# A change to a kernel

A Trainium2 kernel in raw Bass. Each change is traced through the code before it is run; then its result is given, and at the end why.

## The inputs

The reference program's inputs, by name, type and shape:

~~~text
x: float32 [4, 512, 512]
ctx_2048: float32 [4, 512, 512]
g_xattn: float32 [2]
g_ffn: float32 [2]
L0_xattn_w: float32 [512]
L0_xattn_u: float32 [512]
L0_ffn_w1: float32 [2048, 512]
L0_ffn_w2: float32 [2048, 512]
L0_ffn_w3: float32 [512, 2048]
L1_xattn_wq: float32 [512, 512]
L1_xattn_bq: float32 [512]
L1_xattn_wkv: float32 [1024, 512]
L1_xattn_bkv: float32 [1024]
L1_xattn_wp: float32 [512, 512]
L1_xattn_bp: float32 [512]
L1_ffn_gamma: float32 [512]
L1_ffn_W: float32 [512, 512]
~~~

## The kernel

This version passes the check below. Parts that the changes do not touch are left out, as marked.

~~~python
from contextlib import ExitStack
import concourse.bass as bass
from concourse import mybir
F32 = mybir.dt.float32
F16 = mybir.dt.float16
ALU = mybir.AluOpType
ACT = mybir.ActivationFunctionType
AX = mybir.AxisListType
P = 128
BATCH, SEQ, D = 4, 512, 512
TOK = BATCH * SEQ // P
TB = SEQ // P
DB = D // P
FF = 2048
FB = FF // P
FC = FF // 512
GS = 64
NG = 512 // GS
# ... lines 19 to 21 left out
RND = 12582912.0
# ... lines 23 to 25 left out
def up_to(eng, sem, value):
    if isinstance(value, int) and value <= 0:
        return
    eng.wait_ge(sem, value)
# ... lines 30 to 32 left out
    def link(self, ins):
        ins.then_inc(self.sem, 1)
        self.n += 1
        self.eng.wait_ge(self.sem, self.base + self.n)
    def turn(self, per_turn, k):
        self.before, self.per_turn = self.base + self.n, per_turn
# ... lines 39 to 42 left out
def flamingo_kernel(nc, x, ctx_2048, g_xattn, g_ffn, w, u, w1, w2, w3, wq, bq, wkv, bkv, wp, bp, gamma, wl, out):
    stack = ExitStack()
    with stack:
# ... lines 46 to 58 left out
        X = sb("X", [P, TOK, D], F32)
# ... lines 60 to 66 left out
        bp_all = sb("bp_all", [P, D], F32)
# ... lines 68 to 78 left out
        SA, C2, EPSH, C3, WS, LSC, TMPS = (ffs[:, n:n + 1] for n in range(8, 15))
# ... lines 80 to 100 left out
        def part(count, dt, pat=None, **kw):
            n16 = count * (2 if dt == F32 else 1)
            a = B[:, used[0]:used[0] + n16]
            used[0] += n16
            assert used[0] <= NB, used[0]
            if dt == F32:
                a = a.bitcast(F32)
            return a.rearrange(pat, **kw) if pat else a
# ... lines 109 to 115 left out
        wst = [part(3 * 512, F32, "p (w d) -> p w d", w=3) for _ in range(2)]
# ... lines 117 to 119 left out
        ER, FT, EV, SUMW, SUMV, IOTA, UE0, UEV = (T32[:, n, :] for n in range(2, 10))
        UE = [UE0, part(512, F32)]
        YT = part(512, F32)
        JUNK = part(512, F32)
        KF = part(512, F32)
        KHL = [part(2 * 512, F16, "p (h s) -> p h s", h=2) for _ in range(2)]
        VO = [part(512, F32) for _ in range(2)]
        ints = [XN[:, 0:2, :].rearrange("p t d -> p (t d)").bitcast(F16).rearrange("p (k d) -> p k d", k=DB),
                XN[:, 2:4, :].rearrange("p t d -> p (t d)").bitcast(F16).rearrange("p (k d) -> p k d", k=DB),
                CH]
        wl_raw = VT
        used[0] = 0
        PXN, PT, PD = part(512, F32), part(512, F32), part(512, F32)
# ... lines 133 to 139 stand in the diff
        HT = [part(1024, F16, "p (n t) -> p n t", t=P) for _ in range(FC)]
        gsm = part(64, F32, "p (n g) -> p n g", g=NG)
        at = used[0]
        KS = A[:, 0:8192].rearrange("p (h s) -> p h s", h=HEADS)
        QS = A[:, 8192:16384].rearrange("p (h s) -> p h s", h=HEADS)
        PR = [A[:, 16384 + 1024 * n:16384 + 1024 * (n + 1)].bitcast(F32) for n in range(8)]
        QALL = part(2 * DB * TOK * P, F16, "p (h k s) -> p h k s", h=2, k=DB)
        LX, LI = part(D, F32), part(D, F16)
        LT = part(D, F16, "p (k t) -> p k t", k=DB)
        SXB, DIAG = part(P, F32), part(P, F32)
        QF, QB = part(D, F32, "p (k t) -> p k t", k=DB), part(D, F32, "p (k t) -> p k t", k=DB)
        QM, QSC, QR = part(4, F32), part(4, F32), part(4, F32)
        VB = part(TB * D, F32, "p (t d) -> p t d", t=TB)
# ... lines 153 to 159 left out
        OM, OSC, OR, OST = (part(TOK, F32) for _ in range(4))
        used[0] = 0
        OALL = part(TOK * D, F32, "p (t d) -> p t d", t=TOK)
        ACC = [part(SEQ, F32) for _ in range(HG)]
# ... lines 164 to 173 left out
        bank = [stack.enter_context(nc.psum_tensor(f"bank{n}", [P, 512], F32)) for n in range(8)]
# ... lines 175 to 179 left out
        dve_step, act_step, pool_step = sem("dve_step"), sem("act_step"), sem("pool_step")
# ... lines 181 to 197 left out
        a_ps, b_ps, silu_done, h_done, t_done, u_done = sem("a_ps"), sem("b_ps"), sem("silu_done"), sem("h_done"), sem("t_done"), sem("u_done")
        d_done, hi_done, lo_done = sem("d_done"), sem("hi_done"), sem("lo_done")
        hT_in, xT_in = [sem(f"hT_in{j}") for j in range(FC)], [sem(f"xT_in{a}") for a in range(2)]
        down_ps, down_read, ff_done = sem("down_ps"), sem("down_read"), sem("ff_done")
        area_free = sem("area_free")
        st3, rstd3, qs3, rnd3, li3, diag3 = sem("st3"), sem("rstd3"), sem("qs3"), sem("rnd3"), sem("li3"), sem("diag3")
# ... lines 204 to 208 left out
        acc_done, sum_ps, x_biased = sem("acc_done"), sem("sum_ps"), sem("x_biased")
# ... lines 210 to 236 left out
        def there(u):
            return not isinstance(u, int) or u >= 0
# ... lines 239 to 246 left out
        def _(sp):
            for to, frm in ((vrows[0:4, :], by_block(w)), (vrows[4:8, :], by_block(u)), (vrows[8:12, :], by_block(bq)),
                            (vrows[12:16, :], by_block(bkv[0:D])),
                            (TG[:, 0:2], on_all(g_xattn, 2)), (TG[:, 2:4], on_all(g_ffn, 2)),
                            (bv_all[:, :], on_all(bkv[D:2 * D], D)), (bp_all[:, :], on_all(bp, D)),
# ... lines 252 to 254 left out
            sp.dma_start(X[:, 0:TB, :], x_rows[:, 0:TB, :]).then_inc(x_in[0], 16)
# ... lines 256 to 259 left out
            for b in range(1, BATCH):
                sp.dma_start(X[:, TB * b:TB * b + TB, :], x_rows[:, TB * b:TB * b + TB, :]).then_inc(x_in[b], 16)
# ... lines 262 to 298 left out
            def turn_x(i, a):
                sp.wait_ge(xhi, i + 1)
                sp.wait_ge(xlo, i + 1)
                up_to(sp, b_ps, FC * (i - 1))
                sp.dma_start_transpose(XQT[a], PHL.rearrange("p h d -> p (h d)")).then_inc(xT_in[a], 16)
            def turn_h(i, j):
                sp.wait_ge(hi_done, FC * i + j + 1)
                sp.wait_ge(lo_done, FC * i + j + 1)
                up_to(sp, down_ps, FC * i + j - 3)
# ... lines 308 to 310 left out
            for i in range(TOK):
                for j in range(FC):
# ... lines 313 to 315 left out
            sp.wait_ge(b_ps, FC * TOK)
            def load_kv(b, g, first):
                if not first:
# ... lines 319 to 325 left out
            def load_q(b, g):
# ... lines 327 to 329 left out
                for slot, part_ in ((0, 0), (1, 1), (2, 0)):
                    for j in range(HG):
                        sp.dma_start(QS[DH * slot:DH * slot + DH, HG * g + j, :],
                                     QALL[DH * j:DH * j + DH, part_, g, bass.ds(b * SEQ, SEQ)]
# ... lines 334 to 342 left out
            def feed(b, first, last):
                for g in range(DB):
                    at_b, at_g = (b, DB - 1) if g == 0 else (b + 1, g - 1)
                    if not (first and g == 0 or last and g > 0):
# ... lines 347 to 351 left out
            def store(s, live):
                if live(s - LAG):
                    u = s - LAG
                    sp.wait_ge(z_added, u + 1)
                    sp.dma_start(out_rows[:, bass.ds(u * 2, 2), :], X[:, bass.ds(u * 2, 2), :]).then_inc(out_done, 16)
# ... lines 357 to 359 left out
        def _(pool):
# ... lines 361 to 372 left out
            for b in range(BATCH):
                cols = slice(TB * b, TB * b + TB)
                pool.wait_ge(stats_ready, b + 1)
                step.link(nc.gpsimd.tensor_scalar(rs[:, cols], mv[:, cols, 1], 1.0, LN_EPS, ALU.mult, ALU.add))
                step.link(nc.gpsimd.tensor_tensor(rs[:, cols], rs[:, cols], half[:, cols], ALU.pow))
                step.link(nc.gpsimd.tensor_tensor(shift[:, cols], mv[:, cols, 0], rs[:, cols], ALU.mult))
                nc.gpsimd.tensor_scalar(shift[:, cols], shift[:, cols], -1.0, 0.0, ALU.mult, ALU.add).then_inc(rstd_ready, 1)
            pool.wait_ge(vec_act, 2)
            def low_context(b, k):
# ... lines 382 to 386 left out
                nc.gpsimd.tensor_tensor(CL[:, k, :], VT[:, k, :], CH[:, k, :], ALU.subtract).then_inc(ctx_lo, 1)
# ... lines 388 to 398 left out
            def mix(b, first, last):
                for k in range(DB):
# ... lines 401 to 415 left out
                    nc.gpsimd.tensor_tensor(KHL[k % 2][:, 1, :], KF, KHL[k % 2][:, 0, :],
                                            ALU.subtract).then_inc(key_lo, 1)
# ... lines 418 to 427 left out
            def prep(i):
                pool.wait_ge(st2, i + 1)
                step.link(nc.gpsimd.tensor_tensor(rs1[:, 0:1], mv1[:, 0, 1:2], eps[:, 0:1], ALU.add))
                step.link(nc.gpsimd.tensor_tensor(rs1[:, 0:1], rs1[:, 0:1], half[:, 0:1], ALU.pow))
                step.link(nc.gpsimd.tensor_tensor(nm1[:, 0:1], mv1[:, 0, 0:1], rs1[:, 0:1], ALU.mult))
                nc.gpsimd.tensor_tensor(sh1[:, 0:1], held[:, 1:2], nm1[:, 0:1], ALU.subtract).then_inc(rstd2, 1)
            def prep_lo(i):
                pool.wait_ge(xhl, i + 1)
                pool.wait_ge(xhi, i + 1)
                nc.gpsimd.tensor_tensor(PHL[:, 1, :], PD, PHL[:, 0, :], ALU.subtract).then_inc(xlo, 1)
            def lo_part(i, j):
                c = FC * i + j
                pool.wait_ge(d_done, c + 1)
                pool.wait_ge(hi_done, c + 1)
                up_to(pool, hT_in[j], i * 16)
                nc.gpsimd.tensor_tensor(HLb[j][:, 1, :], Db[j % 2], HLb[j][:, 0, :], ALU.subtract).then_inc(lo_done, 1)
            def q_rstd(u):
                pool.wait_ge(st3, u + 1)
                step.link(nc.gpsimd.tensor_tensor(rs1[:, 1:2], mv1[:, 1, 1:2], eps[:, 0:1], ALU.add))
                step.link(nc.gpsimd.tensor_tensor(rs1[:, 1:2], rs1[:, 1:2], half[:, 0:1], ALU.pow))
                step.link(nc.gpsimd.tensor_tensor(nm1[:, 1:2], mv1[:, 1, 0:1], rs1[:, 1:2], ALU.mult))
                nc.gpsimd.tensor_tensor(sh1[:, 1:2], held[:, 1:2], nm1[:, 1:2], ALU.subtract).then_inc(rstd3, 1)
            def q_diag(u):
# ... lines 451 to 460 stand in the diff
                cols = bass.ds(u * P, P)
                nc.gpsimd.tensor_tensor(QALL[:, 1, :, cols], QB, QALL[:, 0, :, cols], ALU.subtract).then_inc(q_lo, 1)
            prep(0)
            prep(1)
            prep_lo(0)
            def tiles(k, last):
                for a in range(2):
# ... lines 468 to 486 stand in the diff
                step.turn(12, k - 2)
# ... lines 488 to 507 stand in the diff
                    for t in (1, 2):
                        for j in range(HG):
                            pool.wait_ge(exp_done, n * 16 + HG * t + j + 1)
                            if t == 1:
                                up_to(pool, sum_ps, n)
                            else:
# ... lines 514 to 520 stand in the diff
                    nc.gpsimd.tensor_tensor(FR, FV, half[:, 0:2], ALU.pow).then_inc(f_ready, 1)
                if live(s - 1):
                    u = s - 1
                    pool.wait_ge(ro_ready, u + 1)
                    on_both = lambda v: v[:, :].rearrange("p (a d) -> p a d", a=1).to_broadcast([P, 2, D])
                    nc.gpsimd.tensor_tensor(RO, RO, on_both(swp_all), ALU.mult).then_inc(ro_scaled, 1)
                    pool.wait_ge(ro_scaled, u + 1)
                    nc.gpsimd.tensor_tensor(held[:, 0:1], held[:, 1:2], held[:, 1:2], ALU.add)
                    rows = X[:, bass.ds(u * 2, 2), :]
                    nc.gpsimd.tensor_tensor(rows, rows, RO, ALU.add).then_inc(x3_ready, 1)
            pipeline(pool, out_step)
        @block.scalar
        def _(act):
            step = Chain(act, act_step)
            act.wait_ge(wkv_in, 16)
            nc.scalar.activation(wkv_hi, wkv_raw, ACT.Copy, scale=WUP).then_inc(wkv_hi_done, 1)
# ... lines 537 to 558 left out
            def normed(b):
                act.wait_ge(rstd_ready, BATCH)
                up_to(act, kT_ps, DB * b)
                for t in range(TB):
                    i = b * TB + t
                    last_ = nc.scalar.activation(XN[:, t, :], X[:, bass.ds(i, 1), :].rearrange("p a d -> p (a d)"),
                                                 ACT.Identity, bias=shift[:, bass.ds(i, 1)], scale=rs[:, bass.ds(i, 1)])
# ... lines 566 to 572 left out
            def weights_out(b, k):
                s = b * DB + k
                act.wait_ge(wT_ps, s + 1)
                rows = bass.ds(s * P, P)
                nc.scalar.copy(W1T[:, :, rows], bank16[4][:, 0:512].rearrange("p (k r) -> p k r", k=DB))
                nc.scalar.copy(W2T[:, :, rows], bank16[4][:, 512:1024].rearrange("p (k r) -> p k r", k=DB))
                nc.scalar.copy(W3T[:, DB * k:DB * k + DB, bass.ds(b * P, P)],
                               bank16[5][:, 0:512].rearrange("p (k r) -> p k r", k=DB)).then_inc(wT_out, 1)
            def mix(b, first, last):
                for k in range(DB):
# ... lines 583 to 591 left out
                    if not (first and k == 0):
# ... lines 593 to 595 left out
                    nc.scalar.activation(KF, bank[6][:, :], ACT.Identity, bias=BK[:, k:k + 1],
# ... lines 597 to 608 left out
                    for n in range(3):
                        ins = nc.scalar.activation(JUNK, wst[k % 2][:, n, :], ACT.Abs,
                                                   accum_out=absw[:, n, bass.ds(s, 1)])
# ... lines 612 to 627 left out
            row = lambda i: X[:, bass.ds(i, 1), :].rearrange("p a d -> p (a d)")
            def prep_norm(i):
                act.wait_ge(rstd2, i + 1)
                up_to(act, xt_done, i)
                nc.scalar.activation(PXN, row(i), ACT.Identity, bias=sh1[:, 0:1], scale=rs1[:, 0:1]).then_inc(pxn_done, 1)
            def prep_round(i):
                act.wait_ge(xt_done, i + 1)
                nc.scalar.activation(PT, PT, ACT.Copy, bias=RND).then_inc(xu_done, 1)
            def prep_hi(i):
                act.wait_ge(xhl, i + 1)
                nc.scalar.copy(PHL[:, 0, :], PD).then_inc(xhi, 1)
            def silu(c, q):
                act.wait_ge(a_ps, c + 1)
                up_to(act, h_done, c - 1)
# ... lines 642 to 648 stand in the diff
                nc.scalar.copy(HLb[j][:, 0, :], Db[j % 2]).then_inc(hi_done, 1)
            def q_norm(u):
                act.wait_ge(rstd3, u + 1)
                up_to(act, li3, u)
                nc.scalar.activation(LX, row(u), ACT.Identity, bias=sh1[:, 1:2], scale=rs1[:, 1:2]).then_inc(lx_done, 1)
            def q_round(u):
                act.wait_ge(qs3, u + 1)
                nc.scalar.activation(LX, LX, ACT.Copy, bias=RND, scale=QR[:, 0:1]).then_inc(rnd3, 1)
            def q_operands(u):
                act.wait_ge(sx_ps, u + 1)
                up_to(act, qp_ps, u)
                up_to(act, qf_ready, u)
                nc.scalar.copy(LT.rearrange("p k t -> p (k t)"), bank16[4][:, 0:D])
                nc.scalar.copy(SXB, bank[4][:, D // 2:D // 2 + P]).then_inc(lt_out, 1)
            def q_bias(u):
                act.wait_ge(qf_ready, u + 1)
                up_to(act, q_lo, u)
                for k in range(DB):
                    last_ = nc.scalar.activation(QB[:, k, :], QF[:, k, :], ACT.Identity, bias=BQ[:, k:k + 1],
                                                 scale=SWQP[:, k:k + 1])
                last_.then_inc(qb_ready, 1)
                act.wait_ge(qb_ready, u + 1)
                nc.scalar.copy(QALL[:, 0, :, bass.ds(u * P, P)], QB).then_inc(q_hi, 1)
            prep_norm(0)
# ... lines 673 to 718 stand in the diff
            def c_out(b, g):
                n = b * DB + g
                act.wait_ge(c_ps, n + 1)
                up_to(act, c_in, n * 32)
                nc.scalar.copy(CT[0:8, :], bank16[4][0:8, 0:512]).then_inc(ct_ready, 1)
            def ot_out(b, g):
                n = b * DB + g
                act.wait_ge(pv_tile, n * TB + TB)
                up_to(act, o_ps, n)
                nc.scalar.copy(OT, bank[6][:, :]).then_inc(ot_ready, 1)
            def attend(b, first, last):
                for g in range(DB):
                    n = b * DB + g
                    for t in range(TB):
                        if t == 0 and not (first and g == 0):
# ... lines 734 to 748 left out
            def out_step(s, live):
                if live(s):
                    for t in range(2):
                        row = OALL[:, bass.ds(s * 2 + t, 1), :].rearrange("p a d -> p (a d)")
                        last = nc.scalar.activation(row, row, ACT.Copy, bias=RND, scale=OR[:, bass.ds(s * 2 + t, 1)])
                    last.then_inc(o_rounded, 1)
                if live(s - 1):
                    act.wait_ge(w_ps, s)
                    up_to(act, x3_ready, s - 1)
                    for t in range(2):
                        last = nc.scalar.activation(RO[:, t, :], bank[t][:, :], ACT.Copy,
                                                    scale=OST[:, bass.ds((s - 1) * 2 + t, 1)])
# ... lines 761 to 769 left out
                if live(s - 2):
                    act.wait_ge(zs_ready, s - 1)
                    for t in range(2):
                        last = nc.scalar.activation(Z[:, t, :], Z[:, t, :], ACT.Copy, bias=RND, scale=ZR[:, t:t + 1])
# ... lines 774 to 777 left out
        def _(pe):
# ... lines 779 to 782 left out
            for g, (src, _, n) in enumerate(T_GROUPS):
# ... lines 784 to 793 left out
                rows = src.rearrange("p (t k d) -> p t k d", k=DB, d=P)
                for t in range(2):
                    for k in range(DB):
                        last = turn(bank16[g % 4][:, (DB * t + k) * P:(DB * t + k + 1) * P], rows[:, 2 * n + t, k, :],
# ... lines 798 to 835 left out
            def mix(b, first, last):
                for k in range(DB):
# ... lines 838 to 842 left out
                    if k == 0 and not first:
# ... lines 844 to 867 left out
                            last_ = turn(bank16[4 + q // 8][:, q % 8 * P:q % 8 * P + P], wsg[:, n, j * P:j * P + P],
                                         id16[:, :])
                    last_.then_inc(wT_ps, 1)
            context_turn(0)
            key_turn(0, 0)
            batches(pe, mix)
            y_turn(DB * BATCH - 1)
            pe.wait_ge(means_in, 1)
            mm(bank[7][:, 0:3], ones[:, :], PART[:, 0:3], start=True, stop=True).then_inc(means_ps, 1)
            pe.wait_ge(ff_scales, 1)
            def up(i, j, k, a, c):
                if j == 0:
                    x_turned(pe, k, a)
# ... lines 881 to 889 stand in the diff
                    last.then_inc(ready, 1)
            def down(i, j, q):
                pe.wait_ge(hT_in[j], (i + 1) * 16)
                if j == 0:
                    up_to(pe, down_read, i - 1)
                for m in range(2 * DB):
                    last = mm(bank[5 + q][:, :], HT[j][:, m, :], W3T[:, DB * j + m % DB, :],
                              start=(j == 0 and m == 0), stop=(j == FC - 1 and m == 2 * DB - 1))
                last.then_inc(down_ps, 1)
            def q_turn(u):
                pe.wait_ge(li3, u + 1)
                up_to(pe, lt_out, u)
                for k in range(DB):
                    turn(bank16[4][:, k * P:k * P + P], LI[:, k * P:k * P + P], id16[:, :])
                pe.wait_ge(diag3, u + 1)
                mm(bank[4][:, D // 2:D // 2 + P], ones[:, :], DIAG, start=True, stop=True).then_inc(sx_ps, 1)
            def q_project(u):
                pe.wait_ge(lt_out, u + 1)
                up_to(pe, qf_ready, u)
                for k in range(DB):
                    for j in range(DB):
                        last_ = mm(bank[7][:, k * P:k * P + P], WQT[:, j, k * P:k * P + P], LT[:, j, :],
                                   start=(j == 0), stop=(j == DB - 1))
                last_.then_inc(qp_ps, 1)
            def tiles(k, first, last):
                for a in range(2):
# ... lines 916 to 925 stand in the diff
            tiles(1, False, False)
# ... lines 927 to 941 stand in the diff
                if n == 0:
                    pe.wait_ge(kv_in[g], b * 64 + 64)
                    pe.wait_ge(q_in[g], b * 192 + 192)
                up_to(pe, row_max, (b * DB + g) * 16 + n - 1)
                mm(bank[n % 2][:, :], QS[0:96, HG * g + j, t * P:t * P + P], KS[0:96, HG * g + j, :],
                   start=True, stop=True).then_inc(row_ps, 1)
            def c_turn(b, g):
                n = b * DB + g
                pe.wait_ge(c_parts, n + 1)
                up_to(pe, den_ready, n - 1)
                for t in range(TB):
                    last_ = turn(bank16[4][0:8, t * P:t * P + P], NHL[:, t, :, :].rearrange("p h j -> p (h j)"), id16[:, :])
# ... lines 954 to 997 left out
            def attend(b, first, last):
                for g in range(DB):
                    opening, closing = first and g == 0, last and g == DB - 1
                    n = 0
                    for t in range(TB):
                        j = 0
                        for what in ORDER[t].split():
                            if what == "r":
                                if not closing:
                                    rows(*following(b, g), n)
# ... lines 1008 to 1019 left out
            pe.wait_ge(down_read, TOK)
            pe.wait_ge(h_done, FC * TOK)
            pe.wait_ge(qf_ready, TOK)
            for n in range(16):
                rows(0, 0, n)
# ... lines 1025 to 1066 left out
        def _(dve):
            step = Chain(dve, dve_step)
            link = step.link
            ts, tt, stt = nc.vector.tensor_scalar, nc.vector.tensor_tensor, nc.vector.scalar_tensor_tensor
            reduce, recip = nc.vector.tensor_reduce, nc.vector.reciprocal
# ... lines 1072 to 1075 left out
            link(tt(UP, U_, NWP, ALU.subtract))
# ... lines 1077 to 1079 left out
            def stats(i):
                nc.vector.bn_stats(st[:, bass.ds(i, 1), :], X[:, bass.ds(i, 1), :])
            dve.wait_ge(wkv_hi_done, 1)
            stt(wkv_lo, wkv_raw, WUP, wkv_hi, ALU.mult, ALU.subtract).then_inc(wkv_lo_done, 1)
            for b in range(1):
                dve.wait_ge(x_in[b], 16)
                for t in range(TB):
                    last = nc.vector.bn_stats(st[:, TB * b + t, :], X[:, TB * b + t, :])
# ... lines 1088 to 1097 left out
            reduce(ABSM[:, 0:4], wq_raw, AX.X, ALU.max, apply_absolute_value=True)
            link(reduce(ABSM[:, 4:8], wp_raw, AX.X, ALU.max, apply_absolute_value=True))
            link(ts(SWQP, ABSM, 1.0 / 127.0, 1e-8, ALU.mult, ALU.max))
            link(recip(RWQP, SWQP))
            for n, raw in enumerate((wq_raw, wp_raw)):
                for k in range(DB):
                    last = ts(raw[:, k, :], raw[:, k, :], RWQP[:, 4 * n + k:4 * n + k + 1], RND, ALU.mult, ALU.add)
                link(last)
                ts(ints[n], raw, RND, 127.0, ALU.subtract, ALU.min).then_inc(ints_done, 1)
# ... lines 1107 to 1109 left out
            link(ts(LSC, bank[6][:, 0:1], 1.0 / (D * D), 1e-5, ALU.mult, ALU.add))
            link(recip(WS, LSC))
            dve.wait_ge(wl_sum, 1)
            link(ts(wl_raw, wl_raw, WS, RND, ALU.mult, ALU.add))
            link(ts(wl_raw, wl_raw, RND, -1.0, ALU.subtract, ALU.max))
# ... lines 1115 to 1120 left out
            for b in range(1, BATCH):
                dve.wait_ge(x_in[b], 16)
                for t in range(TB):
                    last = nc.vector.bn_stats(st[:, TB * b + t, :], X[:, TB * b + t, :])
# ... lines 1125 to 1134 left out
            def residual(b, k):
                dve.wait_ge(yT_ps, b * DB + k + 1)
                rows = X[:, bass.ds(b * TB, TB), k * P:k * P + P]
                stt(rows, bank[3][:, :].rearrange("p (t c) -> p t c", t=TB), TG[:, 0:1], rows,
                    ALU.mult, ALU.add).then_inc(mixed, 1)
            def mix(b, first, last):
                for k in range(DB):
# ... lines 1142 to 1145 left out
                    tt(EV, E[k % 2], VT[:, k, :], ALU.mult).then_inc(ev_ready, 1)
                    nc.vector.tensor_tensor_scan(SUMW, DEC[:, k:k + 1].to_broadcast([P, SEQ]), E[k % 2], 0.0,
                                                 ALU.mult, ALU.add)
                    dve.wait_ge(ev_ready, s + 1)
                    nc.vector.tensor_tensor_scan(SUMV, DEC[:, k:k + 1].to_broadcast([P, SEQ]), EV, 0.0,
                                                 ALU.mult, ALU.add).then_inc(scans_done, 1)
                    dve.wait_ge(scans_done, s + 1)
                    dve.wait_ge(ue_ready, s + 1)
                    stt(UE[k % 2][:, 1:SEQ], SUMW[:, 0:SEQ - 1], US[:, k:k + 1], UE[k % 2][:, 1:SEQ], ALU.mult, ALU.add)
                    dve.wait_ge(uev_ready, s + 1)
                    stt(UEV[:, 1:SEQ], SUMV[:, 0:SEQ - 1], US[:, k:k + 1], UEV[:, 1:SEQ], ALU.mult, ALU.add)
# ... lines 1157 to 1159 left out
                    if not (first and k == 0):
                        residual(*preceding(b, k))
# ... lines 1162 to 1166 left out
                    stt(VO[k % 2], bank[7][:, :], 1.0 / WUP, bv_all[:, :], ALU.mult, ALU.add).then_inc(val_sb, 1)
# ... lines 1168 to 1173 left out
            residual(BATCH - 1, DB - 1)
            link(tt(bp_all[:, :], bp_all[:, :], TG[:, 1:2].to_broadcast([P, D]), ALU.mult))
            dve.wait_ge(abs_done, DB * BATCH)
            reduce(PART[:, 0:3], absw[:, :, :], AX.X, ALU.add).then_inc(means_in, 1)
            dve.wait_ge(means_ps, 1)
            link(ts(MEAN[:, 0:3], bank[7][:, 0:3], 1.0 / (FF * D), 1e-30, ALU.mult, ALU.max))
            link(tt(C3, MEAN[:, 0:1], MEAN[:, 1:2], ALU.mult))
# ... lines 1181 to 1183 left out
            link(tt(C3, TMPS, MEAN[:, 2:3], ALU.mult))
            link(tt(C3, C3, TG[:, 2:3], ALU.mult))
            link(ts(TMPS, MEAN[:, 0:1], 8.0 * XUP, None, ALU.mult))
            link(recip(C2, TMPS))
# ... lines 1188 to 1195 left out
            ts(TMPS, MEAN[:, 0:1], 1.0, None, ALU.mult).then_inc(ff_scales, 1)
            dve.wait_ge(ff_scales, 1)
            grouped = lambda a: a.rearrange("p (g e) -> p g e", g=NG)
            spread = lambda n: gsm[:, n, :].rearrange("p (g e) -> p g e", e=1).to_broadcast([P, NG, GS])
            def prep_stats(i):
                nc.vector.memset(held[:, 3:4], 0.0)
                link(nc.vector.bn_stats(st1[:, 0, :], X[:, bass.ds(i, 1), :].rearrange("p a d -> p (a d)")))
                nc.vector.memset(held[:, 2:3], 0.0)
                nc.vector.bn_aggr(mv1[:, 0, :], st1[:, 0, :]).then_inc(st2, 1)
            def prep_max(i):
                dve.wait_ge(pxn_done, i + 1)
                link(reduce(gsm[:, 4, :], grouped(PXN), AX.X, ALU.max, apply_absolute_value=True))
# ... lines 1208 to 1231 stand in the diff
                else:
                    dve.wait_ge(down_ps, (i + 1) * FC)
                rows = X[:, bass.ds(i, 1), :].rearrange("p a d -> p (a d)")
                stt(rows, bank[5 + q][:, :], C3, rows, ALU.mult, ALU.add).then_inc(down_read, 1)
            def q_stats(u):
                nc.vector.memset(held[:, 3:4], 0.0)
                link(nc.vector.bn_stats(st1[:, 1, :], X[:, bass.ds(u, 1), :].rearrange("p a d -> p (a d)")))
                nc.vector.memset(held[:, 2:3], 0.0)
                nc.vector.bn_aggr(mv1[:, 1, :], st1[:, 1, :]).then_inc(st3, 1)
            def q_max(u):
                dve.wait_ge(lx_done, u + 1)
                up_to(dve, diag3, u)
                link(reduce(QM[:, 0:1], LX, AX.X, ALU.max, apply_absolute_value=True))
                link(ts(QSC[:, 0:1], QM[:, 0:1], 1.0 / 127.0, 1e-8, ALU.mult, ALU.max))
                recip(QR[:, 0:1], QSC[:, 0:1]).then_inc(qs3, 1)
            def q_ints(u):
                dve.wait_ge(rnd3, u + 1)
                up_to(dve, sx_ps, u)
                ts(LI, LX, RND, 127.0, ALU.subtract, ALU.min).then_inc(li3, 1)
            def q_full(u):
                dve.wait_ge(qp_ps, u + 1)
                up_to(dve, q_hi, u)
                tt(QF, bank[7][:, :].rearrange("p (k t) -> p k t", k=DB),
# ... lines 1255 to 1289 stand in the diff
                step.turn(38, k - 2)
# ... lines 1291 to 1311 stand in the diff
            def maxima(b, g, n):
                r = (b * DB + g) * 16 + n
                j, t = n // TB, n % TB
                dve.wait_ge(row_ps, r + 1)
                reduce(NMX[:, t, j:j + 1], bank[n % 2][:, :], AX.X, ALU.max, negate=True).then_inc(row_max, 1)
            def max_parts(b, g):
                dve.wait_ge(row_max, (b * DB + g) * 16 + 16)
                up_to(dve, c_ps, b * DB + g)
                link(nc.vector.tensor_copy(NHL[:, :, 0, :], NMX))
                tt(NHL[:, :, 1, :], NMX, NHL[:, :, 0, :], ALU.subtract).then_inc(c_parts, 1)
            def sums_out(b, g):
                n = b * DB + g
                dve.wait_ge(sum_ps, n + 1)
# ... lines 1325 to 1331 left out
            def normalize(b, g):
# ... lines 1333 to 1335 left out
                tt(OALL[:, bass.ds(b * TB, TB), g * P:g * P + P].rearrange("p t (j e) -> p t j e", j=HG),
# ... lines 1337 to 1339 left out
            def attend(b, first, last):
                for g in range(DB):
                    opening, closing = first and g == 0, last and g == DB - 1
# ... lines 1343 to 1353 left out
                    if not first:
# ... lines 1355 to 1357 left out
                        reduce(OM[:, bass.ds(i, 1)], OALL[:, bass.ds(i, 1), :], AX.X, ALU.max, apply_absolute_value=True)
# ... lines 1359 to 1371 left out
            link(reduce(OM[:, TOK - TB:TOK], OALL[:, TOK - TB:TOK, :], AX.X, ALU.max, apply_absolute_value=True))
# ... lines 1373 to 1375 left out
            pair = lambda a, u: a[:, bass.ds(u * 2, 2), :]
            row = lambda u, t: flat(X[:, bass.ds(u * 2 + t, 1), :])
            def o_ints(u):
                dve.wait_ge(o_rounded, u + 1)
                up_to(dve, oi_ps, u)
                ts(OI, pair(OALL, u), RND, 127.0, ALU.subtract, ALU.min).then_inc(oi_ready, 1)
            def z_stats(u):
# ... lines 1383 to 1391 left out
                ts(FV, mv1[:, 0:2, 1], 1.0 + 1e-6, 1e-6 * LN_EPS, ALU.mult, ALU.add).then_inc(st4, 1)
            def z_scales(u):
                dve.wait_ge(f_ready, u + 1)
                up_to(dve, zi_ready, u)
                for t in range(2):
                    last_ = stt(Z[:, t, :], row(u, t), mv1[:, t, 0:1], gam_all[:, :], ALU.subtract, ALU.mult)
                link(last_)
                link(reduce(ZM, Z, AX.X, ALU.max, apply_absolute_value=True))
                link(tt(ZAM, ZM, FR, ALU.mult))
                link(ts(ZAM, ZAM, 1e-5, None, ALU.add))
                link(recip(ZR, ZAM))
                stt(ZR, ZR, 127.0, FR, ALU.mult, ALU.mult).then_inc(zs_ready, 1)
            def z_ints(u):
                dve.wait_ge(z_rounded, u + 1)
                up_to(dve, zi_ps, u)
                ts(ZI, Z, RND, 127.0, ALU.subtract, ALU.min).then_inc(zi_ready, 1)
            def z_add(u):
                dve.wait_ge(z_ps, u + 1)
                for t in range(2):
                    last_ = stt(row(u, t), bank[2 + t][:, :], ZSC[:, t:t + 1], row(u, t), ALU.mult, ALU.add)
# ... lines 1412 to 1452 left out
~~~

## The check

Each version is built for the chip and then run in the instruction-level simulator with its race detector on. The run must end, and the outputs must be finite and agree with the reference within bounds. A version can fail by a data race, a semaphore race, a deadlock, NaN or inf, wrong values, a read of memory that it has not written, or a refusal by the build. The simulator fills memory that was never written with NaN and refuses most reads of bytes that still belong to an earlier tile. The race detector takes semaphore waits and drains, with what follows from them, as order. Queue order serves between TensorE's matmuls and transposes, except in the row-tile case below; on another engine it does not order a compute instruction's write after an earlier compute instruction's read, whatever the distance. It also counts as data races, when nothing orders them, two engines on one PSUM bank and 32-partition quadrant, reads included; two matmuls from different row tiles of one tiling mode into one bank and quadrant; and two Pool instructions in which different Q7 cores both read or both write the same 16 partitions, the cores being counted from each operand's start partition. A wait on an engine's compute instruction covers its earlier compute instructions. Most reads of SBUF or PSUM bytes last written under another tensor's name are refused, padding included.

## Change 1, to the kernel above

~~~diff
--- before.py
+++ after.py
@@ -133,7 +133,6 @@
         PHL = part(1024, F16, "p (h d) -> p h d", h=2)
         XQT = [part(1024, F16, "p (n t) -> p n t", t=P) for _ in range(2)]
         SAb = [part(512, F32) for _ in range(2)]
-        Hb = [part(512, F32) for _ in range(2)]
         Tb = [part(512, F32) for _ in range(2)]
         Db = [part(512, F32) for _ in range(2)]
         HLb = [part(1024, F16, "p (h d) -> p h d", h=2) for _ in range(FC)]
@@ -451,10 +450,6 @@
                 pool.wait_ge(qs3, u + 1)
                 up_to(pool, sx_ps, u)
                 nc.gpsimd.tensor_tensor(DIAG, id32[:, :], QSC[:, 0:1].to_broadcast([P, P]), ALU.mult).then_inc(diag3, 1)
-            def x_bias(u):
-                pool.wait_ge(qs3, u + 1)
-                rows = X[:, bass.ds(u, 1), :].rearrange("p a d -> p (a d)")
-                nc.gpsimd.tensor_tensor(rows, rows, bp_all[:, :], ALU.add).then_inc(x_biased, 1)
             def q_low(u):
                 pool.wait_ge(q_hi, u + 1)
                 nc.gpsimd.tensor_tensor(held[:, 0:1], held[:, 1:2], held[:, 1:2], ALU.add)
@@ -468,19 +463,17 @@
                     i = 2 * k + a
                     for j in range(FC):
                         if j == 0 and there(i - 3):
-                            x_bias(i - 3)
-                        if j == 0 and there(i - 2):
-                            q_rstd(i - 2)
+                            q_diag(i - 3)
                         if j == 1 and not (last and a == 1):
                             x_turned(pool, k, a)
                             prep_lo(i + 1)
                         if j == 1 and not last:
                             prep(i + 2)
-                        if j == 3 and there(i - 2):
-                            q_diag(i - 2)
+                        if j == 2 and there(i - 2):
+                            q_rstd(i - 2)
+                        if j == 2 and there(i - 4):
+                            q_low(i - 4)
                         lo_part(i, j)
-                        if j == 3 and there(i - 3):
-                            q_low(i - 3)
             tiles(0, False)
             tiles(1, False)
             with pool.Fori(2, TOK // 2 - 1) as k:
@@ -488,20 +481,18 @@
                 tiles(k, False)
             step.turns_over(TOK // 2 - 3)
             tiles(TOK // 2 - 1, True)
+            q_diag(TOK - 3)
             q_rstd(TOK - 2)
-            x_bias(TOK - 3)
-            q_low(TOK - 3)
+            q_low(TOK - 4)
             q_diag(TOK - 2)
             q_rstd(TOK - 1)
-            x_bias(TOK - 2)
+            q_low(TOK - 3)
+            q_diag(TOK - 1)
             q_low(TOK - 2)
-            q_diag(TOK - 1)
-            x_bias(TOK - 1)
             q_low(TOK - 1)
             pool.wait_ge(q_lo, TOK)
             nc.gpsimd.memset(KS[96:98, :, :], 1.0).then_inc(ks_ones, 1)
             pool.wait_ge(ks_ones, 1)
-            pool.wait_ge(x_biased, TOK)
             def add_weights(b, first, last):
                 for g in range(DB):
                     n = b * DB + g
@@ -514,7 +505,10 @@
                                 pool.wait_ge(acc_done, n * 8 + j + 1)
                             nc.gpsimd.tensor_tensor(ACC[j], PR[j] if t == 1 else ACC[j], PR[(HG * t + j) % 8],
                                                     ALU.add).then_inc(acc_done, 1)
+                    rows = X[:, bass.ds(n, 1), :].rearrange("p a d -> p (a d)")
+                    nc.gpsimd.tensor_tensor(rows, rows, bp_all[:, :], ALU.add).then_inc(x_biased, 1)
             batches(pool, add_weights)
+            pool.wait_ge(x_biased, TOK)
             def out_step(s, live):
                 if live(s - 2):
                     pool.wait_ge(st4, s - 1)
@@ -642,7 +636,8 @@
                 nc.scalar.activation(SAb[q], bank[q][:, :], ACT.Silu, scale=SA).then_inc(silu_done, 1)
             def round_up(c, q):
                 act.wait_ge(t_done, c + 1)
-                nc.scalar.activation(Tb[q], Tb[q], ACT.Copy, bias=RND).then_inc(u_done, 1)
+                act.wait_ge(silu_done, c + 1)
+                nc.scalar.activation(bank[q][:, :], Tb[q], ACT.Copy, bias=RND).then_inc(u_done, 1)
             def high(i, j):
                 act.wait_ge(d_done, FC * i + j + 1)
                 up_to(act, hT_in[j], i * 16)
@@ -673,46 +668,47 @@
             prep_round(0)
             prep_hi(0)
             prep_norm(1)
-            def tiles(k, first, last):
+            silu(0, 0)
+            def tiles(k, last):
                 for a in range(2):
                     i = 2 * k + a
                     more = not (last and a == 1)
                     for j in range(FC):
                         c = FC * i + j
-                        n = FC * a + j
-                        silu(c, j % 2)
+                        if j == 0 and there(i - 3):
+                            q_round(i - 3)
                         if more and j == 0:
                             prep_round(i + 1)
                         if more and j == 1:
                             x_turned(act, k, a)
                             prep_hi(i + 1)
-                        if j == 3 and there(i - 2):
-                            q_round(i - 2)
-                        if not (first and n < 1):
-                            high(*((i, j - 1) if j else (i - 1, FC - 1)))
-                        round_up(c, j % 2)
-                        if j == 1 and there(i - 3):
-                            q_operands(i - 3)
-                        if j == 1 and there(i - 2):
-                            q_norm(i - 2)
+                        if j == 1 and there(i - 4):
+                            q_bias(i - 4)
                         if j == 2 and not last:
                             prep_norm(i + 2)
+                        if j == 3 and there(i - 2):
+                            q_norm(i - 2)
                         if j == 3 and there(i - 3):
-                            q_bias(i - 3)
-            tiles(0, True, False)
-            tiles(1, False, False)
+                            q_operands(i - 3)
+                        round_up(c, j % 2)
+                        if more or j < FC - 1:
+                            silu(c + 1, (j + 1) % 2)
+                        high(i, j)
+            tiles(0, False)
+            tiles(1, False)
             with act.Fori(2, TOK // 2 - 1) as k:
-                tiles(k, False, False)
-            tiles(TOK // 2 - 1, False, True)
-            high(TOK - 1, FC - 1)
+                tiles(k, False)
+            tiles(TOK // 2 - 1, True)
+            q_round(TOK - 3)
+            q_bias(TOK - 4)
+            q_norm(TOK - 2)
             q_operands(TOK - 3)
-            q_norm(TOK - 2)
+            q_round(TOK - 2)
+            q_norm(TOK - 1)
             q_bias(TOK - 3)
-            q_round(TOK - 2)
             q_operands(TOK - 2)
-            q_norm(TOK - 1)
+            q_round(TOK - 1)
             q_bias(TOK - 2)
-            q_round(TOK - 1)
             q_operands(TOK - 1)
             q_bias(TOK - 1)
             act.wait_ge(area_free, 1)
@@ -881,9 +877,9 @@
                 q = j % 2
                 for n, (wt, ready) in enumerate(((W1T, a_ps), (W2T, b_ps))):
                     if n == 0:
-                        up_to(pe, silu_done, c - 1)
+                        up_to(pe, d_done, c - 1)
                     else:
-                        up_to(pe, h_done, c - 1)
+                        up_to(pe, t_done, c - 1)
                     for m in range(2 * DB):
                         last = mm(bank[2 * n + q][:, :], XQT[a][:, m, :], wt[:, m % DB, j * 512:j * 512 + 512],
                                   start=(m == 0), stop=(m == 2 * DB - 1))
@@ -916,10 +912,10 @@
                     i = 2 * k + a
                     for j in range(FC):
                         up(i, j, k, a, FC * i + j)
-                        if j == 1 and there(i - 3):
+                        if j == 0 and there(i - 4):
+                            q_project(i - 4)
+                        if j == 2 and there(i - 3):
                             q_turn(i - 3)
-                        if j == 2 and there(i - 3):
-                            q_project(i - 3)
                         if not (first and a == 0):
                             down(i - 1, j, 1 - a)
             tiles(0, True, False)
@@ -927,15 +923,17 @@
             with pe.Fori(2, TOK // 2 - 1) as k:
                 tiles(k, False, False)
             tiles(TOK // 2 - 1, False, True)
+            q_project(TOK - 4)
             down(TOK - 1, 0, 1)
+            down(TOK - 1, 1, 1)
             q_turn(TOK - 3)
-            down(TOK - 1, 1, 1)
+            down(TOK - 1, 2, 1)
+            down(TOK - 1, 3, 1)
             q_project(TOK - 3)
-            for j in range(2, FC):
-                down(TOK - 1, j, 1)
-            for u in (TOK - 2, TOK - 1):
-                q_turn(u)
-                q_project(u)
+            q_turn(TOK - 2)
+            q_project(TOK - 2)
+            q_turn(TOK - 1)
+            q_project(TOK - 1)
             pe.wait_ge(area_free, 1)
             def rows(b, g, n):
                 j, t = n // TB, n % TB
@@ -1208,24 +1206,27 @@
                 link(ts(gsm[:, 5, :], gsm[:, 4, :], 1.0 / 127.0, LN_EPS / 127.0, ALU.mult, ALU.max))
                 link(recip(gsm[:, 6, :], gsm[:, 5, :]))
                 ts(gsm[:, 7, :], gsm[:, 5, :], XUP, None, ALU.mult)
+            def prep_quant(i):
                 tt(grouped(PT), grouped(PXN), spread(6), ALU.mult).then_inc(xt_done, 1)
             def prep_scaled(i):
                 dve.wait_ge(xu_done, i + 1)
                 up_to(dve, xlo, i)
                 stt(grouped(PD), grouped(PT), RND, spread(7), ALU.subtract, ALU.mult).then_inc(xhl, 1)
             def hidden(c, q):
+                H = bank[2 + q][:, :]
                 dve.wait_ge(b_ps, c + 1)
                 dve.wait_ge(silu_done, c + 1)
-                stt(Hb[q], bank[2 + q][:, :], C2, SAb[q], ALU.mult, ALU.mult).then_inc(h_done, 1)
+                up_to(dve, d_done, c)
+                stt(H, H, C2, SAb[q], ALU.mult, ALU.mult).then_inc(h_done, 1)
                 dve.wait_ge(h_done, c + 1)
-                link(reduce(gsm[:, 0, :], grouped(Hb[q]), AX.X, ALU.max, apply_absolute_value=True))
+                link(reduce(gsm[:, 0, :], grouped(H), AX.X, ALU.max, apply_absolute_value=True))
                 link(ts(gsm[:, 1, :], gsm[:, 0, :], 1.0 / 127.0, EPSH, ALU.mult, ALU.max))
                 link(recip(gsm[:, 2, :], gsm[:, 1, :]))
-                tt(grouped(Tb[q]), grouped(Hb[q]), spread(2), ALU.mult).then_inc(t_done, 1)
+                tt(grouped(Tb[q]), grouped(H), spread(2), ALU.mult).then_inc(t_done, 1)
             def scaled(c, q):
                 dve.wait_ge(u_done, c + 1)
                 up_to(dve, lo_done, c - 1)
-                stt(grouped(Db[q]), grouped(Tb[q]), RND, spread(1), ALU.subtract, ALU.mult).then_inc(d_done, 1)
+                stt(grouped(Db[q]), grouped(bank[q][:, :]), RND, spread(1), ALU.subtract, ALU.mult).then_inc(d_done, 1)
             def residual(i, q):
                 if isinstance(i, int):
                     dve.wait_ge(down_ps, FC * (i + 1))
@@ -1255,35 +1256,36 @@
                    SXB.rearrange("p (a t) -> p a t", a=1).to_broadcast([P, DB, P]), ALU.mult).then_inc(qf_ready, 1)
             prep_stats(0)
             prep_max(0)
+            prep_quant(0)
             prep_stats(1)
             prep_scaled(0)
             prep_max(1)
+            prep_quant(1)
             def tiles(k, first, last):
                 for a in range(2):
                     i = 2 * k + a
                     for j in range(FC):
                         c = FC * i + j
-                        n = FC * a + j
-                        if j == 0 and not first:
-                            residual(i - 2, a)
-                        if not (first and n < 1):
-                            scaled(c - 1, (j + 1) % 2)
-                            dve.wait_ge(d_done, c)
                         hidden(c, j % 2)
                         if j == 0 and not (last and a == 1):
                             prep_scaled(i + 1)
-                        if j == 0 and there(i - 2):
+                        if j == 1 and not first:
+                            residual(i - 2, a)
+                        if j == 2 and there(i - 4):
+                            q_full(i - 4)
+                        if j == 3 and not last:
+                            prep_quant(i + 2)
+                        scaled(c, j % 2)
+                        if j == 0 and not last:
+                            prep_stats(i + 2)
+                        if j == 0 and there(i - 3):
+                            q_ints(i - 3)
+                        if j == 1 and there(i - 2):
                             q_stats(i - 2)
-                        if j == 1 and not last:
-                            prep_stats(i + 2)
-                        if j == 2 and there(i - 3):
-                            q_full(i - 3)
-                        if j == 2 and there(i - 2):
-                            q_max(i - 2)
-                        if j == 3 and not last:
+                        if j == 2 and not last:
                             prep_max(i + 2)
                         if j == 3 and there(i - 2):
-                            q_ints(i - 2)
+                            q_max(i - 2)
             tiles(0, True, False)
             tiles(1, False, False)
             with dve.Fori(2, TOK // 2 - 1) as k:
@@ -1291,21 +1293,21 @@
                 tiles(k, False, False)
             step.turns_over(TOK // 2 - 3)
             tiles(TOK // 2 - 1, False, True)
-            C = FC * TOK
-            scaled(C - 1, 1)
             residual(TOK - 2, 0)
             dve.wait_ge(down_read, TOK - 1)
             q_stats(TOK - 2)
-            q_full(TOK - 3)
+            q_ints(TOK - 3)
+            q_full(TOK - 4)
             q_max(TOK - 2)
-            q_ints(TOK - 2)
             residual(TOK - 1, 1)
             dve.wait_ge(down_read, TOK)
             q_stats(TOK - 1)
+            q_full(TOK - 3)
+            q_ints(TOK - 2)
             link(ts(LSC, LSC, 1.0 / 127.0, None, ALU.mult))
             ts(LSC, LSC, TG[:, 3:4], None, ALU.mult).then_inc(area_free, 1)
+            q_max(TOK - 1)
             q_full(TOK - 2)
-            q_max(TOK - 1)
             q_ints(TOK - 1)
             q_full(TOK - 1)
             flat = lambda a: a.rearrange("p a d -> p (a d)")
~~~

### Trace

1. The diff, hunk by hunk.
- `Hb` goes, which frees two 2 KiB SBUF areas.
- Pool: `x_bias` goes. `q_diag(i - 3)` now runs at j=0, `q_rstd(i - 2)` and `q_low(i - 4)` at j=2, and the tail is reordered. The bias add of X row n moves into `add_weights`, and the wait `x_biased >= TOK` moves after it.
- ACT: `round_up` writes `bank[q]` instead of `Tb[q]` and waits on `silu_done`. `silu(c + 1)` follows `round_up(c)`. `q_round(i-3)` is at j=0, `q_bias(i-4)` at j=1, `q_norm(i-2)` and `q_operands(i-3)` at j=3.
- PE: `up` waits on `d_done` and `t_done`. `q_project(i-4)` is at j=0 and `q_turn(i-3)` at j=2.
- DVE: H lives in `bank[2 + q]` and `scaled(c)` follows `hidden(c)` in the same chunk. `prep_quant` is split off. `residual` is at j=1, `q_full(i-4)` at j=2, `q_ints(i-3)` at j=0, `q_max(i-2)` at j=3.

2. Are the new operands legal? `stt(H, H, C2, SAb[q], ...)` has one PSUM tensor input, an SBUF input and an fp32 PSUM output. `tt(grouped(Tb[q]), grouped(H), spread(2), ...)` and the `stt` in `scaled` also have one PSUM tensor each. ACT writes fp32 to `bank[q]`. The Trainium skill's PSUM page allows 4-byte writes by both engines and at most one PSUM tensor input on VectorE. Removing `Hb` only lowers the space. All of them are allowed.

3. Can PE overwrite banks 0/1 too early? Take c=2, q=0: `up_to(pe, d_done, 1)` needs `scaled(0)`, the last reader of bank 0. It waited `u_done >= 1`, and `round_up(0)` waited `silu_done >= 1`. For bank 2, `up_to(pe, t_done, 1)` means that hidden(0)'s final read is over. Both banks are ordered, collisions included.

4. Is anything lost with the removed `dve.wait_ge(d_done, c)`? `hidden` now has `up_to(dve, d_done, c)` before it rewrites `gsm[:, 1, :]`, which `scaled(c-1)` reads. At c=1 that wait is `d_done >= 1`. `Db[q]` is held by `lo_done >= c-1`. That wait keeps the gsm rows safe, but it also used to cover `residual`; step 6 takes that up.

5. Constants of the chains. DVE per turn: hidden 3 x 8 = 24, prep_stats 2, prep_max 3 x 2 = 6, q_stats 2, q_max 2 x 2 = 4, total 38, which matches `step.turn(38, k - 2)`. Pool: prep 3 x 2 plus q_rstd 3 x 2 = 12, matching `step.turn(12, k - 2)`.

6. Does `q_stats` read X behind an unfinished `residual`? At i=2, j=1 the queue holds `hidden(9)`, `residual(0, 0)`, `scaled(9)`, memset, `bn_stats` of X row 0. `scaled(9)` waits `u_done >= 10`, which follows `t_done >= 10`, issued before the residual, so it does not cover it. No printed semaphore orders this read-after-write. Two DVE instructions stand between. The Trainium skill's VectorE page reports that one intervening DVE op removes the stale read it measured; the check's text denies queue order explicitly for a write after a read, not for this direction. This stays a possible race, not a certain one.

7. Pool's bias add. `pool.wait_ge(q_lo, TOK)` precedes it. The q_lo chain goes through q_hi, qf_ready and lx_done, so ACT's last read of each X row is over. Sixteen values of n give 16 increments, enough for `x_biased >= TOK`. Other waits on `x_biased` are not visible.

8. `prep_quant(i+2)` at j=3 reads `gsm[:, 6, :]`, linked in `prep_max(i+2)` at j=2. It overwrites PT, last read by `prep_scaled(i+1)` at j=0, which hidden's own-engine waits at j=1 cover. Nothing is open there.

9. Can the q pipeline advance? Tiles 0 to 3 have no `there(i - 4)`. At i=3, `q_turn(0)` on PE at j=2 needs li3 >= 1, from `q_ints(0)` on DVE at (3, 0), and diag3 >= 1, from Pool at (3, 0). `q_ints(0)` needs `q_round(0)` on ACT at (3, 0), whose qs3 came from `q_max(0)` at (2, 3). `q_operands(0)` on ACT at (3, 3) needs sx_ps >= 1, and `q_turn(0)` supplies it after up(3, 2). Tile 3 therefore completes.

10. Tile 4, the first loop trip (k=2, a=0). PE at j=0 issues `q_project(0)` with lt_out >= 1 met, giving qp_ps = 1. ACT at j=0 passes `round_up(16, 0)`, `silu(17, 1)`, `high(4, 0)`.
ACT at j=1 runs `if j == 1 and there(i - 4): q_bias(i - 4)`, thus `q_bias(0)`, with `act.wait_ge(qf_ready, u + 1)`: qf_ready >= 1. It stands ahead of `round_up(c, j % 2)`, here `round_up(17, 1)`.

11. Who raises qf_ready to 1? Only `q_full` does, and its first call is `if j == 2 and there(i - 4): q_full(i - 4)` on DVE at (4, 2). Before reaching it, DVE must pass (4, 1): `hidden(17)`, `residual(2, 0)`, then `scaled(17, 1)` with `dve.wait_ge(u_done, 18)`. The 18th u_done is `round_up(17, 1)`, queued behind `q_bias(0)` on ACT.
Could an earlier q_full exist? DVE's prologue has only prep calls, tiles 0 to 3 fail `there(i - 4)`, and the remaining calls are in the tail. The cycle is closed: ACT waits for `q_full(0)`, DVE waits for `round_up(17)`. Both queues issue in order, so no timing helps.

12. Could the other placements form a cycle too? Pool's `q_low(i - 4)` at j=2 waits q_hi from the j=1 `q_bias`, and ACT's `q_operands(i - 3)` at j=3 needs qf_ready >= i-3 from the j=2 `q_full`. Those two agree; only q_bias stands one chunk ahead of its producer.

13. Weighing. The ACT/DVE cycle at i=4, j=1 is certain on every schedule. The X read of step 6 would be met sooner, at i=2, but only if the detector refuses distance on the DVE queue for a read after a write. Bank traffic, operand rules and chain counts hold. The forecast is a hang on qf_ready >= 1 against u_done >= 18.

Verdict before the run: it deadlocks (chance of passing: 3 in 100).

### Result

The version failed with a data race.

~~~text
RaceCondition: Single-core race (core 0)
READ(X) without proper synchronization with prior op WRITE(X) which is DVE instruction #347, but this READ is only synchronized with DVE instructions through #346.
Prior Instruction I-9177 : DVE TensorScalarPtr wait:S[down_ps]>=4 out=[dt.float32@X_set:[[8192, 128], [1, 512]]] in=[dt.float32@bank5_set:[[512, 128], [1, 512]], dt.float32@ffs_set+11:[[16, 128], [1, 1]], dt.float32@X_set:[[8192, 128], [1, 512]]] op0=AluOpType.mult reverse0=False op1=AluOpType.add reverse1=False apply_transpose=False is_tensor_scalar_addr=False is_scalar_tensor_tensor=True is_tensor_tensor_scan=False negate_second_output=False  update:S[down_read]++1
Current Instruction I-9182 : DVE BNStats out=[dt.float32@st1_set+6:[[24, 128], [1, 6]]] in=[dt.float32@X_set:[[8192, 128], [1, 512]]]  update:S[dve_step]++1
~~~

## Trying a fix

Step 6 found it: instruction #347, the `down_ps`>=4 TensorScalarPtr, is `residual(0, 0)`, and BNStats I-9182 is `q_stats(0)`, synchronized only through #346. A repair needs `down_read` >= i - 1 before `q_stats`. Steps 10 and 11's `q_bias`/`q_full` cycle remains; here `q_bias` moves to j=2.

~~~diff
--- before.py
+++ after.py
@@ -683,5 +683,5 @@
                             x_turned(act, k, a)
                             prep_hi(i + 1)
-                        if j == 1 and there(i - 4):
+                        if j == 2 and there(i - 4):
                             q_bias(i - 4)
                         if j == 2 and not last:
@@ -1282,4 +1282,5 @@
                             q_ints(i - 3)
                         if j == 1 and there(i - 2):
+                            dve.wait_ge(down_read, i - 1)
                             q_stats(i - 2)
                         if j == 2 and not last:
~~~

`residual(i - 2, a)` raises `down_read` to i - 1 earlier in the same DVE chunk, so the wait closes the race and cannot block. At j=2, `q_full(i - 4)` stands before `scaled`, needing only `silu` from chunk j=1; `q_bias` then gets `qf_ready`, and Pool's `q_low` gets `q_hi`. Chain counts and space do not change. The remaining risk lies in left-out lines: areas laid out after `at` moved, and attention code around the shifted bias add. Chance of passing: 77 in 100.

The patched version passed the check.

The run confirms that both edits together pass; neither was tested alone, and the patched version was not run on a chip. They cure the fault. The forecast's "needing only `silu` from chunk j=1" is false: `hidden` also waits on `b_ps`, and `q_full` on `qp_ps` and `q_hi`. Nothing sound is given up: the earlier place of `q_bias` closed the cycle, and under the check `q_stats` has to wait for `residual`. The tail already has its `down_read` waits.

## Why change 1 failed

The check lists semaphore waits and drains as order and grants queue order only between TensorE instructions, so intervening DVE instructions do not order this read after the write. In the passing kernel `residual(i - 2, a)` stood at j=0, followed by `scaled(c - 1, ...)` and `dve.wait_ge(d_done, c)`, which covered it before `q_stats`.

For a chip it is unclear: the Trainium skill's VectorE page says DRAIN does not make such a read safe, yet one intervening DVE op removed the staleness it measured, for other instructions.

The trace in hindsight. Step 6 found the exact pair but closed with "This stays a possible race, not a certain one", and step 13 ranked it below the hang. The check grants queue order only between TensorE instructions. The printed tail gave a second sign: `dve.wait_ge(down_read, TOK - 1)` stands between `residual(TOK - 2, 0)` and `q_stats(TOK - 2)`, a wait the loop lacks. With that, the race at i=2 is certain and precedes i=4.

The cycle of steps 10 and 11 holds on recount, but no run showed it, since the race stopped the check first. The patched version does not have it: `q_bias(i - 4)` now stands at j=2, and `q_full(i - 4)` is reached before the `scaled` of that chunk. Step 5's chain totals are also right.

To carry over. When a reordering removes a wait between a DVE write and a later DVE read of the same bytes, find a drain between them, or a wait whose increment comes from the write or a later DVE compute instruction, directly or through another engine that waited for one; a wait met by work issued before the write does not cover it, and this checker does not accept intervening DVE instructions instead.
